# A change to a kernel

A Trainium2 kernel in raw Bass. Each change is traced through the code before it is run; then its result is given, and at the end why.

## The inputs

From the reference program:

~~~python
kernel_name = 'mk_vit_tower_postln_d2_tok_img1024_r4_f86a9c'
~~~

The reference program's inputs, by name, type and shape:

~~~text
x: float32 [32, 3, 96, 96]
L0_tok_W: float32 [256, 768]
L0_tok_b: float32 [256]
L0_tok_cls_token: float32 [1, 1, 256]
L0_tok_pos_embedding: float32 [1, 37, 256]
L0_attn_q_heads: float32 [256, 256]
L0_attn_k_heads: float32 [256, 256]
L0_attn_v_heads: float32 [256, 256]
L0_attn_output_proj: float32 [256, 256]
L0_ffn_Wr: float32 [8, 256]
L0_ffn_We: float32 [8, 256, 256]
L1_attn_w_q: float32 [16, 64, 256]
L1_attn_w_k: float32 [16, 64, 256]
L1_attn_w_v: float32 [16, 64, 256]
L1_attn_w_o: float32 [1024, 256]
L1_ffn_w_gate: float32 [1024, 256]
L1_ffn_w_up: float32 [1024, 256]
L1_ffn_w_down: float32 [256, 1024]
~~~

## The kernel

This version passes the check below. Parts that the changes do not touch are left out, as marked.

~~~python
from contextlib import ExitStack
import numpy as np
# ... lines 3 to 8 stand in the diff
ACT = mybir.ActivationFunctionType
AX = mybir.AxisListType
B, SIDE, PATCH, CH = 32, 96, 16, 3
PER_SIDE = SIDE // PATCH
S = PER_SIDE * PER_SIDE + 1
D = 256
PD = CH * PATCH * PATCH
IMG = 3
GT = IMG * S
NG = -(-B // IMG)
KP = PD // 128
KD = D // 128
H = 16
QUADS = 4
D0 = D // H
D1 = 64
W1 = H * D1
KO = W1 // 128
E = 8
CAP = int(S * 2 / E * 1.5) + 1
FF = 1024
KF = FF // 128
EPS = 1e-5
MASKED = -1e30
ROUND = 1.5 * 2.0 ** 23
def fillings(kind, numbers, ahead=0):
# ... lines 35 to 46 left out
FILLS = {k: [x for x, _, _ in A_SLOTS + B_SLOTS].count(k) for k in KINDS}
def vit_tower(nc, xp, consts, pos, cls, tokb, tokw, qk0w, v0w, o0w, wr, we, qk1w, v1w, o1w, wg, wu, wd, out):
    ctx = ExitStack()
    with ctx:
        def sb(name, shape, dt=F32):
            return ctx.enter_context(nc.sbuf_tensor(name, shape, dt))
        def sem(name):
            return ctx.enter_context(nc.semaphore(name))
# ... lines 55 to 63 left out
        ones = sb("ones", [128, 128])
        eps_t = sb("eps_t", [128, 1])
        mhalf = sb("mhalf", [128, 1])
        magic_t = sb("magic_t", [128, 1])
# ... lines 68 to 70 left out
        tokw_t = sb("tokw_t", [128, KP, D])
        qk0w_t = sb("qk0w_t", [128, KD, 2 * D])
# ... lines 73 to 83 stand in the diff
        down_q = wq[:, 2, :].rearrange("p (k n) -> p k n", k=KF)
        wabs = sb("wabs", [128, 3])
        wmean = sb("wmean", [128, 3])
        winv = sb("winv", [128, 3])
        gu_sq = sb("gu_sq", [128, 1])
        gu_size = sb("gu_size", [128, 1])
# ... lines 90 to 93 left out
        v0 = sb("v0", [GT, H, D0 + 1])
        nmax0 = sb("nmax0", [GT, H])
        p0 = sb("p0", [GT, H, GT])
        p0t = sb("p0t", [GT, H, GT])
        rsum0 = sb("rsum0", [GT, H])
        o0 = sb("o0", [GT, D])
# ... lines 100 to 105 stand in the diff
        top_atf = sb("top_atf", [GT, 2])
        first = sb("first", [GT, E])
        second = sb("second", [GT, E])
        chosen = sb("chosen", [GT, E], BF16)
# ... lines 110 to 113 left out
        gate1 = sb("gate1", [GT, E])
        gate2 = sb("gate2", [GT, E])
        gates = sb("gates", [GT, E])
# ... lines 117 to 131 stand in the diff
        hleast = sb("hleast", [GT, 1])
        hstep127 = sb("hstep127", [GT, 1])
        xscale = sb("xscale", [GT, 1])
# ... lines 135 to 154 stand in the diff
        lnv = sb("lnv", [GT, 4])
        rstd = sb("rstd", [GT, 4])
        banks = [ctx.enter_context(nc.psum_tensor(f"bank{i}", [128, 512], F32)) for i in range(8)]
# ... lines 158 to 164 stand in the diff
        tables_ready = sem("tables_ready")
        wabs_ready, wmean_ready = sem("wabs_ready"), sem("wmean_ready")
        winv_ready, gu_sq_ready, gu_size_ready = sem("winv_ready"), sem("gu_sq_ready"), sem("gu_size_ready")
        wclip, wround, wq_ready = sem("wclip"), sem("wround"), sem("wq_ready")
        wsum_full = sem("wsum_full")
        nmax_ready = [sem("nmax0_ready"), sem("nmax1_ready")]
        shifted = [sem("shifted0"), sem("shifted1")]
        probs = [sem("probs0"), sem("probs1")]
        rsum_ready = [sem("rsum0_ready"), sem("rsum1_ready")]
        ln_stats = [sem(f"ln_stats{i}") for i in range(4)]
        ln_var = [sem(f"ln_var{i}") for i in range(4)]
        ln_log = [sem(f"ln_log{i}") for i in range(4)]
        ln_rstd = [sem(f"ln_rstd{i}") for i in range(4)]
        h1_ready, h2_ready, h3_ready, out_ready = sem("h1_ready"), sem("h2_ready"), sem("h3_ready"), sem("out_ready")
        z1_ready, z2_ready = sem("z1_ready"), sem("z2_ready")
        top_ready, at_ready, atf_ready = sem("top_ready"), sem("at_ready"), sem("atf_ready")
        onehot_ready, chosen_ready, gap_ready, egap_ready = sem("onehot_ready"), sem("chosen_ready"), sem("gap_ready"), sem("egap_ready")
        esum_ready, share_ready = sem("esum_ready"), sem("share_ready")
        gate1_ready, gate2_ready = sem("gate1_ready"), sem("gate2_ready")
        xmax_ready, xstep_ready, xscale_ready = sem("xmax_ready"), sem("xstep_ready"), sem("xscale_ready")
        hstep127_ready, hleast_ready = sem("hstep127_ready"), sem("hleast_ready")
        xstep2_ready, hstep_ready = sem("xstep2_ready"), sem("hstep_ready")
        xr_ready, xq_ready = sem("xr_ready"), sem("xq_ready")
        relu_ready, relu2_ready, hid_ready = sem("relu_ready"), sem("relu2_ready"), sem("hid_ready")
        hmax_ready, hmax0_ready, hsize_ready, hscale_ready = sem("hmax_ready"), sem("hmax0_ready"), sem("hsize_ready"), sem("hscale_ready")
        ystep_ready = sem("ystep_ready")
        hidr0_ready, hidr_ready, hq_ready = sem("hidr0_ready"), sem("hidr_ready"), sem("hq_ready")
        def bank_of(stage, kind, u=0):
            slots, n, base = (A_SLOTS, A_BANKS, 0) if stage == "A" else (B_SLOTS, B_BANKS, A_BANKS)
            return banks[base + [x[:2] for x in slots].index((kind, u)) % n]
        def drained_when(kind, u, g):
# ... lines 196 to 199 left out
            if kind == "moe":
                return drained["moe"], E * g + 2 * u + 2
            if kind == "gu":
                return (relu_ready, hid_ready)[u % 2], 2 * g + u // 2 + 1
            return drained[kind], FILLS[kind] * g + u + 1
        def claim(pe, stage, kind, u, g):
            slots, n = (A_SLOTS, A_BANKS) if stage == "A" else (B_SLOTS, B_BANKS)
            at = [x[:2] for x in slots].index((kind, u))
            turn = g - slots[at][2]
            while True:
                at -= n
                if at < 0:
                    at, turn = at + len(slots), turn - 1
                k, v, ahead = slots[at]
                if not isinstance(g, int):
                    pe.wait_ge(*drained_when(k, v, turn + ahead))
                elif turn + ahead >= NG:
                    continue
                elif turn + ahead >= 0:
                    pe.wait_ge(*drained_when(k, v, turn + ahead))
# ... lines 220 to 224 left out
        def _(sp):
            sp.dma_start(cst[:, :], consts).then_inc(w_in["const"], 16)
            sp.dma_start(pos_t[:, :, :], pos).then_inc(w_in["const"], 16)
            sp.dma_start(cls_t[:, :], cls).then_inc(w_in["const"], 16)
            sp.dma_start(tokb_t[:, :], tokb).then_inc(w_in["const"], 16)
            sp.dma_start(tokw_t[:, :, :], tokw).then_inc(w_in["tok"], 16)
            sp.dma_start(x_in[:, :, :], xp[0]).then_inc(x_ready, 16)
# ... lines 232 to 247 stand in the diff
            with sp.Fori(1, NG - 1) as g:
                sp.wait_ge(full["tok"], g + 1)
                sp.dma_start(x_in[:, :, :], xp[g + 1]).then_inc(x_ready, 16)
# ... lines 251 to 253 left out
            sp.wait_ge(out_done, 16 * NG)
        @block.tensor
# ... lines 256 to 261 stand in the diff
                    pe.wait_ge(x_ready, 16 * g + 16)
                ps = bank_of("A", "tok")
                for m in halves:
                    for k in range(KP):
                        last = mm(ps[:, m * GT:(m + 1) * GT], tokw_t[:, k, m * 128:(m + 1) * 128], x_in[:, k, :],
                                  k == 0, k == KP - 1)
                if halves[-1] == KD - 1:
                    last.then_inc(full["tok"], 1)
            def project0(g):
                ps = claim(pe, "A", "qk0", 0, g)
                pe.wait_ge(drained["tok"], g + 1)
# ... lines 273 to 284 left out
            def scores0(g, j):
                ps = claim(pe, "A", "s0", j, g)
                if j == 0:
                    pe.wait_ge(drained["qk0"], g + 1)
# ... lines 289 to 293 left out
            def flip_probs(g, layer, j):
                ps = claim(pe, "AB"[layer], f"p{layer}", j, g)
                pe.wait_ge(probs[layer], QUADS * g + j + 1)
# ... lines 297 to 300 left out
            def mix0(g, j):
                if j == 0:
                    claim(pe, "A", "o0", 0, g)
                    pe.wait_ge(drained["v0"], g + 1)
                ps = bank_of("A", "o0")
                pe.wait_ge(drained["p0"], QUADS * g + j + 1)
# ... lines 307 to 310 left out
            def out0_flip(g):
                ps = claim(pe, "A", "t0", 0, g)
                pe.wait_ge(drained["o0"], g + 1)
                for k in range(KD):
                    last = nc.tensor.transpose(ps[:, k * GT:(k + 1) * GT], o0[:, k * 128:(k + 1) * 128], ident[0:GT, 0:GT])
                last.then_inc(full["t0"], 1)
            def out0(g):
                ps = claim(pe, "A", "y0", 0, g)
                pe.wait_ge(drained["t0"], g + 1)
# ... lines 320 to 324 left out
            def h1_flip(g):
# ... lines 326 to 329 left out
                last.then_inc(full["h1t"], 1)
            def route(g):
                ps = claim(pe, "A", "logit", 0, g)
                pe.wait_ge(drained["h1t"], g + 1)
                for k in range(KD):
                    last = mm(ps[0:GT, 0:E], h1t[:, k, :], wr_t[:, k, :], k == 0, k == KD - 1)
# ... lines 336 to 343 stand in the diff
                pe.wait_ge(chosen_ready, g + 1)
                mm(ps[0:GT, 0:E], before_b[:, :], chosen[:, :]).then_inc(full["place"], 1)
            def h2_flip(g):
                ps = claim(pe, "B", "h2t", 0, g)
# ... lines 348 to 350 left out
                last.then_inc(full["h2t"], 1)
            def project1(g, u):
                ps = claim(pe, "B", "qk1", u, g)
                if u == 0:
                    pe.wait_ge(drained["h2t"], g + 1)
                for m in range(4):
                    for k in range(KD):
                        c = (4 * u + m) * 128
                        last = mm(ps[:, m * GT:(m + 1) * GT], qk1w_t[:, k, c:c + 128], h2t[:, k, :], k == 0, k == KD - 1)
# ... lines 360 to 367 stand in the diff
                pe.wait_ge(drained["qk1"], 4 * g + 2 * (j // 2) + 2)
                mask(ps)
                r = slice(64 * (j % 2), 64 * (j % 2) + 64)
                for i in range(4):
                    t = 4 * (j // 2) + i
                    last = mm(ps[0:GT, i * GT:(i + 1) * GT], q1[r, t, :], k1[r, t, :], False, i == 3)
                last.then_inc(full["s1"], 1)
            def mix1(g, j):
                ps = claim(pe, "B", "o1", j, g)
                if j == 0:
                    pe.wait_ge(drained["v1"], 2 * g + 2)
                pe.wait_ge(drained["p1"], QUADS * g + j + 1)
# ... lines 380 to 382 left out
                last.then_inc(full["o1"], 1)
            def out1_flip(g, u):
                ps = claim(pe, "B", "t1", u, g)
                pe.wait_ge(drained["o1"], QUADS * g + 2 * u + 2)
                for i in range(4):
                    c = (4 * u + i) * 128
                    last = nc.tensor.transpose(ps[:, i * GT:(i + 1) * GT], o1[:, c:c + 128], ident[0:GT, 0:GT])
                last.then_inc(full["t1"], 1)
            def out1(g, half):
# ... lines 392 to 398 stand in the diff
                ps = claim(pe, "B", "xqt", 0, g)[:, :].bitcast(BF16)
                pe.wait_ge(xq_ready, g + 1)
                for k in range(KD):
                    last = nc.tensor.transpose(ps[:, k * 112:k * 112 + GT], xq[:, k * 128:(k + 1) * 128], ident_b[0:GT, 0:GT])
                last.then_inc(full["xqt"], 1)
            def gate_up(g, u):
                ps = claim(pe, "B", "gu", u, g)
                if u == 0:
                    pe.wait_ge(drained["xqt"], g + 1)
                    pe.wait_ge(wq_ready, 3)
# ... lines 409 to 412 left out
            def hq_flip(g, u):
                ps = claim(pe, "B", "hqt", u, g)[:, :].bitcast(BF16)
                pe.wait_ge(hq_ready, 2 * g + u + 1)
                for i in range(4):
                    c = (4 * u + i) * 128
                    last = nc.tensor.transpose(ps[:, i * 112:i * 112 + GT], hq[:, c:c + 128], ident_b[0:GT, 0:GT])
                last.then_inc(full["hqt"], 1)
            def down(g):
                ps = claim(pe, "B", "down", 0, g)
                pe.wait_ge(drained["hqt"], 2 * g + 2)
# ... lines 423 to 431 stand in the diff
                project0(g)
                values0(g)
                pe.wait_ge(tables_ready, 6)
                for j in range(QUADS):
                    scores0(g, j)
                for j in range(QUADS):
                    flip_probs(g, 0, j)
                for j in range(QUADS):
# ... lines 440 to 450 stand in the diff
                experts(g, 2)
                experts(g, 3)
                project0(g + 1)
                values0(g + 1)
# ... lines 455 to 462 stand in the diff
                project1(g, 3)
                values1(g, 0)
                for j in range(QUADS):
                    scores1(g, j)
                values1(g, 1)
                for j in range(QUADS):
# ... lines 469 to 483 left out
            def both(a, b, more=True):
# ... lines 485 to 534 left out
                project1(a, 2)
                down(b)
# ... lines 537 to 544 stand in the diff
            both(NG - 1, NG - 2, more=False)
            stage_b(NG - 1)
        @block.scalar
        def _(act):
            def copy(o, i, scale=1.0):
                return nc.scalar.activation(o, i, ACT.Copy, scale=scale)
            def rows(ps, n):
                return ps[:, 0:n * GT].rearrange("p (k t) -> p k t", k=n)
            def keep_qk0(g):
# ... lines 554 to 557 left out
                copy(k0[:, :, :], ps[:, 2:4, :]).then_inc(drained["qk0"], 1)
            def keep_v0(g):
                act.wait_ge(full["v0"], g + 1)
                ps = bank_of("A", "v0")
                copy(v0[:, :, 0:D0], ps[0:GT, 0:D].rearrange("p (h d) -> p h d", h=H)).then_inc(drained["v0"], 1)
            def exponentials(g, layer, j):
                act.wait_ge(shifted[layer], QUADS * g + j + 1)
                p = (p0, p1)[layer][:, 4 * j:4 * j + 4, :]
                nc.scalar.activation(p, p, ACT.Exp).then_inc(probs[layer], 1)
            def keep_flipped(g, layer, j):
# ... lines 568 to 576 stand in the diff
                dst = (q1, k1)[u % 2][:, 4 * (u // 2):4 * (u // 2) + 4, :]
                copy(dst, ps, D1 ** -0.5 if u % 2 == 0 else 1.0).then_inc(drained["qk1"], 1)
            def keep_v1(g, u):
# ... lines 580 to 585 stand in the diff
            def round_x(g):
                act.wait_ge(xscale_ready, g + 1)
                nc.scalar.activation(xr[:, :], h3[:, :], ACT.Identity, scale=xscale[:, :], bias=magic_t[0:GT, :]).then_inc(xr_ready, 1)
            def keep_xqt(g):
                act.wait_ge(full["xqt"], g + 1)
                ps = bank_of("B", "xqt")[:, :].bitcast(BF16)[:, 0:KD * 112].rearrange("p (k t) -> p k t", k=KD)
                copy(xqt[:, :, :], ps[:, :, 0:GT]).then_inc(drained["xqt"], 1)
            def relu_gate(g, half):
# ... lines 594 to 596 left out
                nc.scalar.activation(relu[:, half, :], bank_of("B", "gu", 2 * half)[0:GT, :], ACT.Relu).then_inc(relu_ready, 1)
                act.wait_ge(relu_ready, 2 * g + half + 1)
                nc.scalar.activation(relu[:, half, :], relu[:, half, :], ACT.Square).then_inc(relu2_ready, 1)
            def round_h1(g):
                act.wait_ge(hscale_ready, g + 1)
                nc.scalar.activation(hidr[:, 512:1024], hid[:, 1, :], ACT.Identity, scale=hscale[:, :],
                                     bias=magic_t[0:GT, :]).then_inc(hidr_ready, 1)
            def keep_hqt(g, u):
                act.wait_ge(full["hqt"], 2 * g + u + 1)
# ... lines 606 to 634 stand in the diff
                for j in range(QUADS):
                    exponentials(g, 1, j)
                keep_v1(g, 1)
# ... lines 638 to 644 stand in the diff
                relu_gate(g, 1)
                round_h1(g)
                keep_hqt(g, 0)
                keep_hqt(g, 1)
            def both(a, b, more=True):
# ... lines 650 to 655 left out
                for j in range(QUADS):
                    if j < 2:
                        keep_flipped(a, 0, 2 + j)
                    exponentials(b, 1, j)
# ... lines 660 to 669 stand in the diff
                if more:
                    keep_qk0(a + 1)
                relu_gate(b, 0)
# ... lines 673 to 679 stand in the diff
                keep_hqt(b, 0)
                keep_hqt(b, 1)
# ... lines 682 to 685 left out
            act.wait_ge(w_in["const"], 64)
# ... lines 687 to 694 left out
        def _(dve):
            def keep_h0t(g):
                dve.wait_ge(full["tok"], g + 1)
# ... lines 698 to 701 left out
                last.then_inc(drained["tok"], 1)
            def shift(g, layer, j):
                dve.wait_ge(full[f"s{layer}"], QUADS * g + j + 1)
                ps = bank_of("AB"[layer], f"s{layer}", j)[0:GT, 0:4 * GT].rearrange("p (h t) -> p h t", h=4)
                nm = (nmax0, nmax1)[layer][:, 4 * j:4 * j + 4]
                nc.vector.tensor_reduce(nm, ps, AX.X, ALU.max, negate=True).then_inc(nmax_ready[layer], 1)
                dve.wait_ge(nmax_ready[layer], QUADS * g + j + 1)
# ... lines 709 to 711 left out
                dve.wait_ge(shifted[layer], QUADS * g + j + 1)
            def normalise(g, layer, j, heads, width, dst):
                kind = f"o{layer}"
                per = FILLS[kind]
                dve.wait_ge(full[kind], per * g + j + 1)
                ps = bank_of("AB"[layer], kind, j)[0:GT, 0:heads * (width + 1)].rearrange("p (h d) -> p h d", h=heads)
                rs = (rsum0, rsum1)[layer][:, heads * j:heads * (j + 1)]
                nc.vector.reciprocal(rs, ps[:, :, width]).then_inc(rsum_ready[layer], 1)
                dve.wait_ge(rsum_ready[layer], per * g + j + 1)
                nc.vector.tensor_tensor(dst.rearrange("p (h d) -> p h d", h=heads), ps[:, :, 0:width],
                                        rs.unsqueeze(2).to_broadcast([GT, heads, width]), ALU.mult).then_inc(drained[kind], 1)
# ... lines 723 to 726 left out
                nc.vector.bn_aggr(mv[:, i, :], stats[:, i, :]).then_inc(ln_var[i], 1)
            def standardise(g, i, dst, src):
# ... lines 729 to 734 stand in the diff
            def norm0_back(g):
                standardise(g, 0, h1[:, :], bank_of("A", "y0")[0:GT, 0:D]).then_inc(h1_ready, 1)
            def choose(g):
                dve.wait_ge(full["logit"], g + 1)
                dve.nop(nofuse=True)
                lg = bank_of("A", "logit")[0:GT, 0:E]
# ... lines 741 to 743 left out
                nc.vector.max_index(top_at[:, :], top[:, :], lg).then_inc(drained["logit"], 1)
                nc.vector.tensor_tensor(gap[:, :], top[:, 1:2], top[:, 0:1], ALU.subtract).then_inc(gap_ready, 1)
                dve.wait_ge(drained["logit"], g + 1)
                nc.vector.tensor_copy(top_atf[:, :], top_at[:, 0:2]).then_inc(atf_ready, 1)
                dve.wait_ge(atf_ready, g + 1)
                nc.vector.tensor_scalar(first[:, :], iota, top_atf[:, 0:1], None, ALU.is_equal).then_inc(onehot_ready, 1)
                nc.vector.tensor_scalar(second[:, :], iota, top_atf[:, 1:2], None, ALU.is_equal).then_inc(onehot_ready, 1)
                dve.wait_ge(onehot_ready, 2 * g + 2)
                nc.vector.tensor_tensor(chosen[:, :], first[:, :], second[:, :], ALU.add).then_inc(chosen_ready, 1)
            def gate_sum(g):
                dve.wait_ge(egap_ready, g + 1)
                nc.vector.tensor_scalar(esum[:, :], egap[:, :], 1.0, None, ALU.add).then_inc(esum_ready, 1)
                nc.vector.scalar_tensor_tensor(gate1[:, :], second[:, :], egap[:, :], first[:, :], ALU.mult, ALU.add).then_inc(gate1_ready, 1)
            def gate_share(g):
                dve.wait_ge(esum_ready, g + 1)
                nc.vector.reciprocal(share[:, :], esum[:, :]).then_inc(share_ready, 1)
            def gate_softmax(g):
                dve.wait_ge(share_ready, g + 1)
                dve.wait_ge(gate1_ready, g + 1)
                nc.vector.tensor_scalar(gate2[:, :], gate1[:, :], share[:, :], None, ALU.mult).then_inc(gate2_ready, 1)
            def gate_keep(g):
                dve.wait_ge(full["place"], g + 1)
                dve.wait_ge(gate2_ready, g + 1)
                nc.vector.scalar_tensor_tensor(gates[:, :], bank_of("A", "place")[0:GT, 0:E], float(CAP), gate2[:, :],
                                               ALU.is_lt, ALU.mult).then_inc(drained["place"], 1)
            def add_experts(g, u):
                dve.wait_ge(full["moe"], 4 * g + u + 1)
                if u == 0:
                    dve.wait_ge(drained["place"], g + 1)
# ... lines 773 to 786 left out
                nc.vector.tensor_tensor(z1[:, :], bank_of("B", "y1")[0:GT, 0:D], h2[:, :], ALU.add).then_inc(drained["y1"], 1)
# ... lines 788 to 807 left out
            def h_least(g):
                dve.wait_ge(hstep_ready, g + 1)
                nc.vector.tensor_scalar(hstep127[:, :], hstep[:, :], 127.0 / EPS, None, ALU.mult).then_inc(hstep127_ready, 1)
                dve.wait_ge(hstep127_ready, g + 1)
                nc.vector.reciprocal(hleast[:, :], hstep127[:, :]).then_inc(hleast_ready, 1)
            def hidden(g, half):
                dve.wait_ge(full["gu"], 4 * g + 2 * half + 2)
                dve.wait_ge(relu2_ready, 2 * g + half + 1)
                nc.vector.tensor_tensor(hid[:, half, :], relu[:, half, :], bank_of("B", "gu", 2 * half + 1)[0:GT, :], ALU.mult).then_inc(hid_ready, 1)
                dve.wait_ge(hid_ready, 2 * g + half + 1)
                nc.vector.tensor_reduce(hmax[:, half:half + 1], hid[:, half, :], AX.X, ALU.max, apply_absolute_value=True).then_inc(hmax_ready, 1)
            def h_size0(g):
                dve.wait_ge(hmax_ready, 2 * g + 1)
                dve.wait_ge(hleast_ready, g + 1)
                nc.vector.tensor_scalar(hmax0[:, :], hmax[:, 0:1], 1.0 / 127.0, hleast[:, :], ALU.mult, ALU.max).then_inc(hmax0_ready, 1)
            def h_scale(g):
                dve.wait_ge(hmax_ready, 2 * g + 2)
                dve.wait_ge(hmax0_ready, g + 1)
                nc.vector.tensor_scalar(hsize[:, :], hmax[:, 1:2], 1.0 / 127.0, hmax0[:, :], ALU.mult, ALU.max).then_inc(hsize_ready, 1)
                dve.wait_ge(hsize_ready, g + 1)
                nc.vector.reciprocal(hscale[:, :], hsize[:, :]).then_inc(hscale_ready, 1)
            def round_h0(g):
                dve.wait_ge(hscale_ready, g + 1)
                nc.vector.tensor_scalar(hidr[:, 0:512], hid[:, 0, :], hscale[:, :], ROUND, ALU.mult, ALU.add).then_inc(hidr0_ready, 1)
            def y_step(g):
                nc.vector.scalar_tensor_tensor(ystep[:, :], hsize[:, :], hstep[:, :], wmean[0:GT, 2:3], ALU.mult, ALU.mult).then_inc(ystep_ready, 1)
            def quantise_h(g, half):
                c = slice(half * 512, half * 512 + 512)
                dve.wait_ge((hidr0_ready, hidr_ready)[half], g + 1)
                nc.vector.tensor_scalar(hq[:, c], hidr[:, c], ROUND, 127.0, ALU.subtract, ALU.min).then_inc(hq_ready, 1)
            def norm3(g):
                dve.wait_ge(full["down"], g + 1)
                dve.wait_ge(ystep_ready, g + 1)
                nc.vector.scalar_tensor_tensor(z2[:, :], bank_of("B", "down")[0:GT, 0:D], ystep[:, :], h3[:, :],
                                               ALU.mult, ALU.add).then_inc(drained["down"], 1)
                dve.wait_ge(drained["down"], g + 1)
                variance(g, 3, z2[:, :])
                if later(g):
                    dve.wait_ge(out_done, 16 * g)
                standardise(g, 3, res[:, :], z2[:, :]).then_inc(out_ready, 1)
            def stage_a(g):
# ... lines 849 to 880 stand in the diff
                x_step(g)
                x_scale(g)
# ... lines 883 to 894 left out
            def both(a, b, more=True):
                for j in range(2, QUADS):
                    shift(a, 0, j)
                for j in range(QUADS):
                    shift(b, 1, j)
                normalise(a, 0, 0, H, D0, o0[:, :])
# ... lines 901 to 909 stand in the diff
                gate_share(a)
                gate_softmax(a)
# ... lines 912 to 934 left out
                y_step(b)
                if more:
# ... lines 937 to 957 stand in the diff
                nc.vector.tensor_scalar(pos_t[:, k, 0:1], pos_t[:, k, 0:1], cls_t[:, k:k + 1], None, ALU.add).then_inc(posb_sum, 1)
            nc.vector.tensor_copy(ident_b[:, :], ident).then_inc(tables_ready, 1)
            nc.vector.tensor_copy(mask_b[:, :, :], mask_f.unsqueeze(1).to_broadcast([GT, 4, GT])).then_inc(tables_ready, 1)
            nc.vector.tensor_copy(before_b[:, :], before_f).then_inc(tables_ready, 1)
            nc.vector.memset(eps_t[:, :], EPS).then_inc(tables_ready, 1)
# ... lines 963 to 972 stand in the diff
            both(NG - 1, NG - 2, more=False)
            stage_b(NG - 1)
        @block.gpsimd
        def _(pool):
            def deviation(g, i):
                pool.wait_ge(ln_var[i], g + 1)
                pool.nop(nofuse=True)
# ... lines 980 to 996 stand in the diff
def kernel(**inputs):
# ... lines 998 to 1000 left out
    def rows(w, k):
        return np.ascontiguousarray(w.reshape(k, 128, -1).transpose(1, 0, 2))
# ... lines 1003 to 1024 left out
    qk1 = np.concatenate([pair(q, 0), pair(k, 0), pair(q, 1), pair(k, 1)], 1)
    data = {
        "xp": xp, "consts": consts,
        "pos": a["L0_tok_pos_embedding"].reshape(S, KD, 128).transpose(2, 1, 0),
        "cls": a["L0_tok_cls_token"].reshape(KD, 128).T,
        "tokb": a["L0_tok_b"].reshape(KD, 128).T,
        "tokw": rows(a["L0_tok_W"].T, KP),
        "qk0w": rows(qk0, KD),
# ... lines 1033 to 1042 stand in the diff
    }
    nc = _bacc.Bacc("TRN2", target_bir_lowering=False, num_devices=1)
# ... lines 1045 to 1053 left out
~~~

## The check

Each version is built for the chip and then run in the instruction-level simulator with its race detector on. The run must end, and the outputs must be finite and agree with the reference within bounds. A version can fail by a data race, a semaphore race, a deadlock, NaN or inf, wrong values, a read of memory that it has not written, or a refusal by the build. The simulator fills memory that was never written with NaN and refuses most reads of bytes that still belong to an earlier tile.

## Change 1, to the kernel above

~~~diff
--- before.py
+++ after.py
@@ -3,6 +3,7 @@
 import concourse.bass as bass
 from concourse import mybir
 F32 = mybir.dt.float32
+F32R = mybir.dt.float32r
 BF16 = mybir.dt.bfloat16
 U32 = mybir.dt.uint32
 ALU = mybir.AluOpType
@@ -73,11 +74,13 @@
         v0w_t = sb("v0w_t", [128, KD, D])
         o0w_t = sb("o0w_t", [128, KD, D])
         wr_t = sb("wr_t", [128, KD, E])
-        we_t = sb("we_t", [128, KD, E * D])
         qk1w_t = sb("qk1w_t", [128, KD, 2 * W1])
-        v1w_t = sb("v1w_t", [128, KD, W1])
-        o1w_t = sb("o1w_t", [128, KO, D])
-        wff = sb("wff", [128, 3, 2048])
+        we_part = [sb(f"we_{x}", [128, KD * E * D], F32R) for x in ("hi", "lo")]
+        v1w_part = [sb(f"v1w_{x}", [128, KD * W1], F32R) for x in ("hi", "lo")]
+        o1w_part = [sb(f"o1w_{x}", [128, KO * D], F32R) for x in ("hi", "lo")]
+        we_hi, we_lo = [w[:, :].rearrange("p (k n) -> p k n", k=KD) for w in we_part]
+        v1w_hi, v1w_lo = [w[:, :].rearrange("p (k n) -> p k n", k=KD) for w in v1w_part]
+        o1w_hi, o1w_lo = [w[:, :].rearrange("p (k n) -> p k n", k=KO) for w in o1w_part]
         wq = sb("wq", [128, 3, 2048], BF16)
         gate_q = wq[:, 0, :].rearrange("p (k n) -> p k n", k=KD)
         up_q = wq[:, 1, :].rearrange("p (k n) -> p k n", k=KD)
@@ -100,6 +103,8 @@
         o0t = sb("o0t", [128, KD, GT])
         h1 = sb("h1", [GT, D])
         h1t = sb("h1t", [128, KD, GT])
+        h1t_hi = sb("h1t_hi", [128, KD, GT], F32R)
+        h1t_lo = sb("h1t_lo", [128, KD, GT], F32R)
         logit = sb("logit", [GT, E])
         top = sb("top", [GT, 8])
         top_at = sb("top_at", [GT, 8], U32)
@@ -117,15 +122,28 @@
         acc = sb("acc", [GT, D])
         h2 = sb("h2", [GT, D])
         h2t = sb("h2t", [128, KD, GT])
-        q1 = sb("q1", [128, 8, GT])
-        k1 = sb("k1", [128, 8, GT])
-        v1 = sb("v1", [GT, H, D1 + 1])
+        h2t_hi = sb("h2t_hi", [128, KD, GT], F32R)
+        h2t_lo = sb("h2t_lo", [128, KD, GT], F32R)
+        space1 = sb("space1", [128, 2 * H * GT + H * (D1 + 1) + W1 + 2 * 8 * GT])
+        at = 0
+        p1 = space1[0:GT, at:at + H * GT].rearrange("p (h t) -> p h t", h=H)
+        at += H * GT
+        p1t = space1[0:GT, at:at + H * GT].rearrange("p (h t) -> p h t", h=H)
+        at += H * GT
+        v1 = space1[0:GT, at:at + H * (D1 + 1)].rearrange("p (h d) -> p h d", h=H)
+        at += H * (D1 + 1)
+        o1 = space1[0:GT, at:at + W1]
+        at += W1
+        q1 = space1[:, at:at + 8 * GT].rearrange("p (k t) -> p k t", k=8)
+        at += 8 * GT
+        k1 = space1[:, at:at + 8 * GT].rearrange("p (k t) -> p k t", k=8)
+        we_raw = space1[:, 0:4096]
+        v1w_raw = space1[:, 4096:6144]
+        up_raw = space1[:, 0:2048]
         nmax1 = sb("nmax1", [GT, H])
-        p1 = sb("p1", [GT, H, GT])
-        p1t = sb("p1t", [GT, H, GT])
         rsum1 = sb("rsum1", [GT, H])
-        o1 = sb("o1", [GT, W1])
-        o1t = sb("o1t", [128, KO, GT])
+        o1t_hi = sb("o1t_hi", [128, KO, GT], F32R)
+        o1t_lo = sb("o1t_lo", [128, KO, GT], F32R)
         z1 = sb("z1", [GT, D])
         h3 = sb("h3", [GT, D])
         xmax = sb("xmax", [GT, 1])
@@ -135,20 +153,25 @@
         xstep = sb("xstep", [GT, 1])
         xstep2 = sb("xstep2", [GT, 1])
         hstep = sb("hstep", [GT, 1])
-        xr = sb("xr", [GT, D])
+        space2 = sb("space2", [128, 4096])
+        relu = space2[0:GT, 0:1024].rearrange("p (u n) -> p u n", u=2)
+        hid = space2[0:GT, 1024:2048].rearrange("p (u n) -> p u n", u=2)
+        hidr = space2[0:GT, 2048:3072]
+        hq = space2[0:GT, 3072:3584].bitcast(BF16)
+        xr = space2[0:GT, 3584:3840]
+        z2 = space2[0:GT, 3840:4096]
+        o1w_raw = space2[:, 0:2048]
+        gate_raw = space2[:, 2048:4096]
+        down_raw = space2[:, 0:2048]
+        ff_raw = (gate_raw, up_raw, down_raw)
         xq = sb("xq", [GT, D], BF16)
         xqt = sb("xqt", [128, KD, GT], BF16)
-        relu = sb("relu", [GT, 2, 512])
-        hid = sb("hid", [GT, 2, 512])
-        hidr = sb("hidr", [GT, FF])
         hmax = sb("hmax", [GT, 2])
         hmax0 = sb("hmax0", [GT, 1])
         hsize = sb("hsize", [GT, 1])
         hscale = sb("hscale", [GT, 1])
         ystep = sb("ystep", [GT, 1])
-        hq = sb("hq", [GT, FF], BF16)
         hqt = sb("hqt", [128, KF, GT], BF16)
-        z2 = sb("z2", [GT, D])
         res = sb("res", [GT, D])
         stats = sb("stats", [GT, 4, 6])
         mv = sb("mv", [GT, 4, 2])
@@ -158,7 +181,9 @@
         full = {k: sem("full_" + k) for k in KINDS}
         drained = {k: sem("drained_" + k) for k in KINDS if k not in ("s0", "s1", "y0", "gu")}
         w_in = {k: sem("in_" + k) for k in
-                ["const", "tok", "l0", "moe", "qk1", "v1", "o1", "ff"]}
+                ["const", "tok", "l0", "wr", "we", "qk1", "v1", "o1", "gate", "up", "down"]}
+        part_hi, part_lo = sem("part_hi"), sem("part_lo")
+        h1t_parts, h2t_parts, t1_hi = sem("h1t_parts"), sem("h2t_parts"), sem("t1_hi")
         x_ready = sem("x_ready")
         out_done = sem("out_done")
         posb_sum = sem("posb_sum")
@@ -232,16 +257,18 @@
             sp.dma_start(qk0w_t[:, :, :], qk0w).then_inc(w_in["l0"], 16)
             sp.dma_start(v0w_t[:, :, :], v0w).then_inc(w_in["l0"], 16)
             sp.dma_start(o0w_t[:, :, :], o0w).then_inc(w_in["l0"], 16)
-            sp.dma_start(wr_t[:, :, :], wr).then_inc(w_in["moe"], 16)
-            sp.dma_start(we_t[:, :, :], we).then_inc(w_in["moe"], 16)
+            sp.dma_start(wr_t[:, :, :], wr).then_inc(w_in["wr"], 16)
+            sp.dma_start(we_raw, we).then_inc(w_in["we"], 16)
             sp.wait_ge(full["tok"], 1)
             sp.dma_start(x_in[:, :, :], xp[1]).then_inc(x_ready, 16)
-            sp.dma_start(wff[:, 0, :], wg).then_inc(w_in["ff"], 16)
-            sp.dma_start(wff[:, 1, :], wu).then_inc(w_in["ff"], 16)
-            sp.dma_start(wff[:, 2, :], wd).then_inc(w_in["ff"], 16)
+            sp.dma_start(gate_raw, wg).then_inc(w_in["gate"], 16)
+            sp.dma_start(v1w_raw, v1w).then_inc(w_in["v1"], 16)
+            sp.dma_start(o1w_raw, o1w).then_inc(w_in["o1"], 16)
             sp.dma_start(qk1w_t[:, :, :], qk1w).then_inc(w_in["qk1"], 16)
-            sp.dma_start(v1w_t[:, :, :], v1w).then_inc(w_in["v1"], 16)
-            sp.dma_start(o1w_t[:, :, :], o1w).then_inc(w_in["o1"], 16)
+            sp.wait_ge(part_lo, 2)
+            sp.dma_start(up_raw, wu).then_inc(w_in["up"], 16)
+            sp.wait_ge(part_lo, 6)
+            sp.dma_start(down_raw, wd).then_inc(w_in["down"], 16)
             def store(g):
                 sp.wait_ge(out_ready, g + 1)
                 sp.dma_start(out[g], res[:, :]).then_inc(out_done, 16)
@@ -256,6 +283,10 @@
         def _(pe):
             def mm(o, l, r, first=True, last=True):
                 return nc.tensor.matmul(o, l, r, start=first, stop=last)
+            def mm_parts(o, l_hi, l_lo, r_hi, r_lo, first, last):
+                mm(o, l_hi, r_hi, first, False)
+                mm(o, l_hi, r_lo, False, False)
+                return mm(o, l_lo, r_hi, False, last)
             def embed(g, halves=(0, 1)):
                 if halves[0] == 0:
                     claim(pe, "A", "tok", 0, g)
@@ -336,8 +367,12 @@
                 last.then_inc(full["logit"], 1)
             def experts(g, u):
                 ps = claim(pe, "A", "moe", u, g)
+                if u == 0:
+                    pe.wait_ge(h1t_parts, g + 1)
+                c = slice(u * 512, (u + 1) * 512)
                 for k in range(KD):
-                    last = mm(ps[0:GT, :], h1t[:, k, :], we_t[:, k, u * 512:(u + 1) * 512], k == 0, k == KD - 1)
+                    last = mm_parts(ps[0:GT, :], h1t_hi[:, k, :], h1t_lo[:, k, :], we_hi[:, k, c], we_lo[:, k, c],
+                                    k == 0, k == KD - 1)
                 last.then_inc(full["moe"], 1)
             def places(g):
                 ps = claim(pe, "A", "place", 0, g)
@@ -360,8 +395,12 @@
                 last.then_inc(full["qk1"], 1)
             def values1(g, u):
                 ps = claim(pe, "B", "v1", u, g)
+                if u == 0:
+                    pe.wait_ge(h2t_parts, g + 1)
+                c = slice(u * 512, (u + 1) * 512)
                 for k in range(KD):
-                    last = mm(ps[0:GT, :], h2t[:, k, :], v1w_t[:, k, u * 512:(u + 1) * 512], k == 0, k == KD - 1)
+                    last = mm_parts(ps[0:GT, :], h2t_hi[:, k, :], h2t_lo[:, k, :], v1w_hi[:, k, c], v1w_lo[:, k, c],
+                                    k == 0, k == KD - 1)
                 last.then_inc(full["v1"], 1)
             def scores1(g, j):
                 ps = claim(pe, "B", "s1", j, g)
@@ -392,7 +431,8 @@
                 ps = claim(pe, "B", "y1", 0, g) if half == 0 else bank_of("B", "y1")
                 pe.wait_ge(drained["t1"], 2 * g + half + 1)
                 for k in range(4 * half, 4 * half + 4):
-                    last = mm(ps[0:GT, 0:D], o1t[:, k, :], o1w_t[:, k, :], k == 0, k == KO - 1)
+                    last = mm_parts(ps[0:GT, 0:D], o1t_hi[:, k, :], o1t_lo[:, k, :], o1w_hi[:, k, :], o1w_lo[:, k, :],
+                                    k == 0, k == KO - 1)
                 if half:
                     last.then_inc(full["y1"], 1)
             def xq_flip(g):
@@ -423,9 +463,9 @@
                 for k in range(KF):
                     last = mm(ps[0:GT, 0:D], hqt[:, k, :], down_q[:, k, :], k == 0, k == KF - 1)
                 last.then_inc(full["down"], 1)
-            def sum_sizes():
-                pe.wait_ge(wabs_ready, 3)
-                mm(bank_of("B", "xqt")[:, 0:3], ones[:, :], wabs[:, :]).then_inc(wsum_full, 1)
+            def sum_sizes(i, n):
+                pe.wait_ge(wabs_ready, i + n)
+                mm(bank_of("B", "s1")[:, i:i + n], ones[:, :], wabs[:, i:i + n]).then_inc(wsum_full, 1)
             def stage_a(g):
                 embed(g)
                 pe.wait_ge(w_in["l0"], 48)
@@ -440,11 +480,12 @@
                     mix0(g, j)
                 out0_flip(g)
                 out0(g)
-                sum_sizes()
+                sum_sizes(0, 2)
                 h1_flip(g)
-                pe.wait_ge(w_in["moe"], 32)
                 embed(g + 1)
+                pe.wait_ge(w_in["wr"], 16)
                 route(g)
+                pe.wait_ge(part_lo, 4)
                 experts(g, 0)
                 places(g)
                 experts(g, 1)
@@ -455,8 +496,8 @@
                 scores0(g + 1, 0)
                 scores0(g + 1, 1)
                 h2_flip(g)
+                sum_sizes(2, 1)
                 pe.wait_ge(w_in["qk1"], 16)
-                pe.wait_ge(wmean_ready, 1)
                 for u in range(3):
                     project1(g, u)
             def stage_b(g):
@@ -537,8 +578,8 @@
             pe.wait_ge(w_in["const"], 64)
             pe.wait_ge(w_in["tok"], 16)
             stage_a(0)
-            pe.wait_ge(w_in["v1"], 16)
-            pe.wait_ge(w_in["o1"], 16)
+            pe.wait_ge(part_lo, 6)
+            pe.wait_ge(wmean_ready, 2)
             both(1, 0)
             with pe.Fori(2, NG - 1) as g:
                 both(g, g - 1)
@@ -568,9 +609,9 @@
                 act.wait_ge(full[f"p{layer}"], QUADS * g + j + 1)
                 ps = bank_of("AB"[layer], f"p{layer}", j)
                 copy((p0t, p1t)[layer][:, 4 * j:4 * j + 4, :], rows(ps, 4)[0:GT]).then_inc(drained[f"p{layer}"], 1)
-            def keep_rows(g, stage, kind, dst, n, u=0, per=1):
-                act.wait_ge(full[kind], per * g + u + 1)
-                copy(dst, rows(bank_of(stage, kind, u), n)).then_inc(drained[kind], 1)
+            def keep_o0t(g):
+                act.wait_ge(full["t0"], g + 1)
+                copy(o0t[:, :, :], rows(bank_of("A", "t0"), KD)).then_inc(drained["t0"], 1)
             def keep_qk1(g, u):
                 act.wait_ge(full["qk1"], 4 * g + u + 1)
                 ps = rows(bank_of("B", "qk1", u), 4)
@@ -580,6 +621,16 @@
                 act.wait_ge(full["v1"], 2 * g + u + 1)
                 ps = bank_of("B", "v1", u)
                 copy(v1[:, 8 * u:8 * u + 8, 0:D1], ps[0:GT, :].rearrange("p (h d) -> p h d", h=8)).then_inc(drained["v1"], 1)
+            def keep_flipped_rows(g, stage, kind, dst, hi):
+                act.wait_ge(full[kind], g + 1)
+                ps = rows(bank_of(stage, kind), KD)
+                copy(dst, ps)
+                copy(hi, ps).then_inc(drained[kind], 1)
+            def keep_o1t_hi(g, u):
+                act.wait_ge(full["t1"], 2 * g + u + 1)
+                copy(o1t_hi[:, 4 * u:4 * u + 4, :], rows(bank_of("B", "t1", u), 4)).then_inc(t1_hi, 1)
+            def weight_hi(w_hi, raw, c):
+                copy(w_hi[:, c], raw[:, c]).then_inc(part_hi, 1)
             def gap_exp(g):
                 act.wait_ge(gap_ready, g + 1)
                 nc.scalar.activation(egap[:, :], gap[:, :], ACT.Exp).then_inc(egap_ready, 1)
@@ -606,29 +657,35 @@
                 ps = bank_of("B", "hqt", u)[:, :].bitcast(BF16)[:, 0:4 * 112].rearrange("p (k t) -> p k t", k=4)
                 copy(hqt[:, 4 * u:4 * u + 4, :], ps[:, :, 0:GT]).then_inc(drained["hqt"], 1)
             def ternary_round(i):
-                if i == 0:
-                    act.wait_ge(winv_ready, 1)
-                nc.scalar.activation(wff[:, i, :], wff[:, i, :], ACT.Identity, scale=winv[:, i:i + 1], bias=magic_t[:, :]).then_inc(wround, 1)
+                act.wait_ge(winv_ready, 1 + i // 2)
+                nc.scalar.activation(ff_raw[i], ff_raw[i], ACT.Identity, scale=winv[:, i:i + 1], bias=magic_t[:, :]).then_inc(wround, 1)
             def stage_a(g):
                 keep_qk0(g)
                 keep_v0(g)
+                act.wait_ge(w_in["we"], 16)
                 for j in range(QUADS):
                     exponentials(g, 0, j)
+                    weight_hi(we_part[0], we_raw, slice(1024 * j, 1024 * j + 1024))
                 for j in range(QUADS):
                     keep_flipped(g, 0, j)
-                keep_rows(g, "A", "t0", o0t[:, :, :], KD)
-                keep_rows(g, "A", "h1t", h1t[:, :, :], KD)
+                act.wait_ge(w_in["v1"], 16)
+                weight_hi(v1w_part[0], v1w_raw, slice(0, 2048))
+                keep_o0t(g)
+                act.wait_ge(w_in["o1"], 16)
+                weight_hi(o1w_part[0], o1w_raw, slice(0, 2048))
+                keep_flipped_rows(g, "A", "h1t", h1t[:, :, :], h1t_hi[:, :, :])
                 ternary_round(0)
                 gap_exp(g)
                 ternary_round(1)
-                ternary_round(2)
                 keep_qk0(g + 1)
                 keep_v0(g + 1)
-                keep_rows(g, "B", "h2t", h2t[:, :, :], KD)
+                keep_flipped_rows(g, "B", "h2t", h2t[:, :, :], h2t_hi[:, :, :])
+                act.wait_ge(part_lo, 5)
                 for u in range(3):
                     keep_qk1(g, u)
                 exponentials(g + 1, 0, 0)
                 exponentials(g + 1, 0, 1)
+                ternary_round(2)
             def stage_b(g):
                 keep_qk1(g, 3)
                 keep_v1(g, 0)
@@ -638,7 +695,7 @@
                 for j in range(QUADS):
                     keep_flipped(g, 1, j)
                 for u in range(2):
-                    keep_rows(g, "B", "t1", o1t[:, 4 * u:4 * u + 4, :], 4, u, 2)
+                    keep_o1t_hi(g, u)
                 round_x(g)
                 keep_xqt(g)
                 relu_gate(g, 0)
@@ -660,10 +717,10 @@
                 keep_v1(b, 1)
                 for j in range(QUADS):
                     keep_flipped(b, 1, j)
-                keep_rows(a, "A", "t0", o0t[:, :, :], KD)
-                keep_rows(b, "B", "t1", o1t[:, 0:4, :], 4, 0, 2)
-                keep_rows(b, "B", "t1", o1t[:, 4:8, :], 4, 1, 2)
-                keep_rows(a, "A", "h1t", h1t[:, :, :], KD)
+                keep_o0t(a)
+                keep_o1t_hi(b, 0)
+                keep_o1t_hi(b, 1)
+                keep_flipped_rows(a, "A", "h1t", h1t[:, :, :], h1t_hi[:, :, :])
                 gap_exp(a)
                 round_x(b)
                 keep_xqt(b)
@@ -673,7 +730,7 @@
                 relu_gate(b, 1)
                 if more:
                     keep_v0(a + 1)
-                keep_rows(a, "B", "h2t", h2t[:, :, :], KD)
+                keep_flipped_rows(a, "B", "h2t", h2t[:, :, :], h2t_hi[:, :, :])
                 round_h1(b)
                 keep_qk1(a, 0)
                 keep_qk1(a, 1)
@@ -729,6 +786,14 @@
                 dve.wait_ge(ln_var[i], g + 1)
                 dve.wait_ge(ln_rstd[i], g + 1)
                 return nc.vector.tensor_scalar(dst, src, mv[:, i, 0:1], rstd[:, i:i + 1], ALU.subtract, ALU.mult)
+            def o1t_low(g, u):
+                dve.wait_ge(t1_hi, 2 * g + u + 1)
+                c = slice(4 * u, 4 * u + 4)
+                ps = bank_of("B", "t1", u)[:, 0:4 * GT].rearrange("p (k t) -> p k t", k=4)
+                nc.vector.tensor_tensor(o1t_lo[:, c, :], ps, o1t_hi[:, c, :].bitcast(F32), ALU.subtract).then_inc(drained["t1"], 1)
+            def weight_lo(number, parts, raw, c):
+                dve.wait_ge(part_hi, number)
+                nc.vector.tensor_tensor(parts[1][:, c], raw[:, c], parts[0][:, c].bitcast(F32), ALU.subtract).then_inc(part_lo, 1)
             def norm0_front(g):
                 dve.wait_ge(full["y0"], g + 1)
                 variance(g, 0, bank_of("A", "y0")[0:GT, 0:D])
@@ -849,32 +914,41 @@
                 keep_h0t(g)
                 for j in range(QUADS):
                     shift(g, 0, j)
-                ternary_sums()
+                    weight_lo(j + 1, we_part, we_raw, slice(1024 * j, 1024 * j + 1024))
+                ternary_sum(0, "gate")
+                ternary_sum(1, "up")
                 normalise(g, 0, 0, H, D0, o0[:, :])
                 norm0_front(g)
-                ternary_sizes()
+                ternary_sizes(0, 2)
                 norm0_back(g)
+                weight_lo(5, v1w_part, v1w_raw, slice(0, 2048))
+                nc.vector.memset(v1[:, :, D1:D1 + 1], 1.0)
+                weight_lo(6, o1w_part, o1w_raw, slice(0, 2048))
                 choose(g)
                 gate_sum(g)
                 gate_share(g)
                 gate_softmax(g)
                 keep_h0t(g + 1)
-                ternary_clip(0)
                 gate_keep(g)
-                ternary_clip(1)
+                ternary_keep(0)
                 for u in range(4):
                     add_experts(g, u)
                 norm1_front(g)
                 norm1_back(g)
+                ternary_sum(2, "down")
                 shift(g + 1, 0, 0)
                 shift(g + 1, 0, 1)
-                ternary_clip(2)
-                dve.wait_ge(gu_size_ready, 1)
+                ternary_keep(1)
+                ternary_sizes(2, 1)
             def stage_b(g):
                 for j in range(QUADS):
                     shift(g, 1, j)
-                for j in range(QUADS):
+                for j in range(2):
                     normalise(g, 1, j, 4, D1, o1[:, 256 * j:256 * j + 256])
+                o1t_low(g, 0)
+                for j in range(2, QUADS):
+                    normalise(g, 1, j, 4, D1, o1[:, 256 * j:256 * j + 256])
+                o1t_low(g, 1)
                 norm2_front(g)
                 norm2_back(g)
                 x_max(g)
@@ -901,9 +975,11 @@
                 for j in range(2):
                     normalise(b, 1, j, 4, D1, o1[:, 256 * j:256 * j + 256])
                 norm0_front(a)
+                o1t_low(b, 0)
                 for j in range(2, 4):
                     normalise(b, 1, j, 4, D1, o1[:, 256 * j:256 * j + 256])
                 norm0_back(a)
+                o1t_low(b, 1)
                 choose(a)
                 norm2_front(b)
                 gate_sum(a)
@@ -937,21 +1013,24 @@
                     shift(a + 1, 0, 0)
                     shift(a + 1, 0, 1)
                 norm3(b)
-            def ternary_sums():
-                dve.wait_ge(w_in["ff"], 48)
-                for i in range(3):
-                    nc.vector.tensor_reduce(wabs[:, i:i + 1], wff[:, i, :], AX.X, ALU.add, apply_absolute_value=True).then_inc(wabs_ready, 1)
-            def ternary_sizes():
-                dve.wait_ge(wsum_full, 1)
-                nc.vector.tensor_scalar(wmean[:, :], bank_of("B", "xqt")[:, 0:3], 1.0 / (D * FF), EPS, ALU.mult, ALU.max).then_inc(wmean_ready, 1)
-                dve.wait_ge(wmean_ready, 1)
-                nc.vector.reciprocal(winv[:, :], wmean[:, :]).then_inc(winv_ready, 1)
-                nc.vector.tensor_tensor(gu_sq[:, :], wmean[:, 0:1], wmean[:, 0:1], ALU.mult).then_inc(gu_sq_ready, 1)
-                dve.wait_ge(gu_sq_ready, 1)
-                nc.vector.tensor_tensor(gu_size[:, :], gu_sq[:, :], wmean[:, 1:2], ALU.mult).then_inc(gu_size_ready, 1)
-            def ternary_clip(i):
+            def ternary_sum(i, name):
+                dve.wait_ge(w_in[name], 16)
+                nc.vector.tensor_reduce(wabs[:, i:i + 1], ff_raw[i], AX.X, ALU.add, apply_absolute_value=True).then_inc(wabs_ready, 1)
+            def ternary_sizes(i, n):
+                c = slice(i, i + n)
+                dve.wait_ge(wsum_full, 1 + i // 2)
+                nc.vector.tensor_scalar(wmean[:, c], bank_of("B", "s1")[:, c], 1.0 / (D * FF), EPS, ALU.mult, ALU.max).then_inc(wmean_ready, 1)
+                dve.wait_ge(wmean_ready, 1 + i // 2)
+                nc.vector.reciprocal(winv[:, c], wmean[:, c]).then_inc(winv_ready, 1)
+                if i == 0:
+                    nc.vector.tensor_tensor(gu_sq[:, :], wmean[:, 0:1], wmean[:, 0:1], ALU.mult).then_inc(gu_sq_ready, 1)
+                    dve.wait_ge(gu_sq_ready, 1)
+                    nc.vector.tensor_tensor(gu_size[:, :], gu_sq[:, :], wmean[:, 1:2], ALU.mult).then_inc(gu_size_ready, 1)
+            def ternary_keep(i):
                 dve.wait_ge(wround, i + 1)
-                nc.vector.tensor_scalar(wff[:, i, :], wff[:, i, :], ROUND + 1.0, ROUND - 1.0, ALU.min, ALU.max).then_inc(wclip, 1)
+                nc.vector.tensor_scalar(ff_raw[i], ff_raw[i], ROUND + 1.0, ROUND - 1.0, ALU.min, ALU.max).then_inc(wclip, 1)
+                dve.wait_ge(wclip, i + 1)
+                nc.vector.tensor_scalar(wq[:, i, :], ff_raw[i], ROUND, None, ALU.subtract).then_inc(wq_ready, 1)
             dve.wait_ge(w_in["const"], 64)
             for k in range(KD):
                 nc.vector.tensor_scalar(pos_t[:, k, 1:S], pos_t[:, k, 1:S], tokb_t[:, k:k + 1], None, ALU.add).then_inc(posb_sum, 1)
@@ -963,10 +1042,11 @@
             nc.vector.memset(magic_t[:, :], ROUND).then_inc(tables_ready, 1)
             nc.vector.memset(mhalf[:, :], -0.5).then_inc(tables_ready, 1)
             nc.vector.memset(v0[:, :, D0:D0 + 1], 1.0)
-            nc.vector.memset(v1[:, :, D1:D1 + 1], 1.0)
             nc.vector.memset(ones[:, :], 1.0)
             dve.wait_ge(posb_sum, 2 * KD)
             stage_a(0)
+            dve.wait_ge(gu_size_ready, 1)
+            ternary_keep(2)
             both(1, 0)
             with dve.Fori(2, NG - 1) as g:
                 both(g, g - 1)
@@ -980,17 +1060,22 @@
                 nc.gpsimd.tensor_scalar(lnv[:, i:i + 1], mv[:, i, 1:2], EPS, None, ALU.add).then_inc(ln_log[i], 1)
                 pool.wait_ge(ln_log[i], g + 1)
                 nc.gpsimd.tensor_tensor(rstd[:, i:i + 1], lnv[:, i:i + 1], mhalf[0:GT, :], ALU.pow).then_inc(ln_rstd[i], 1)
+            def low_part(g, kind, lo, hi, whole, ready):
+                pool.wait_ge(drained[kind], g + 1)
+                nc.gpsimd.tensor_tensor(lo[:, :, :], whole[:, :, :], hi[:, :, :].bitcast(F32), ALU.subtract).then_inc(ready, 1)
+            def turn(a, b):
+                deviation(a, 0)
+                low_part(a, "h1t", h1t_lo, h1t_hi, h1t, h1t_parts)
+                if b is not None:
+                    deviation(b, 2)
+                deviation(a, 1)
+                low_part(a, "h2t", h2t_lo, h2t_hi, h2t, h2t_parts)
+                if b is not None:
+                    deviation(b, 3)
             pool.wait_ge(tables_ready, 6)
-            deviation(0, 0)
-            deviation(0, 1)
-            for i in range(3):
-                pool.wait_ge(wclip, i + 1)
-                nc.gpsimd.tensor_scalar(wq[:, i, :], wff[:, i, :], ROUND, None, ALU.subtract).then_inc(wq_ready, 1)
+            turn(0, None)
             with pool.Fori(1, NG) as g:
-                deviation(g, 0)
-                deviation(g - 1, 2)
-                deviation(g, 1)
-                deviation(g - 1, 3)
+                turn(g, g - 1)
             deviation(NG - 1, 2)
             deviation(NG - 1, 3)
 _ORDER = ["xp", "consts", "pos", "cls", "tokb", "tokw", "qk0w", "v0w", "o0w", "wr", "we", "qk1w", "v1w", "o1w", "wg", "wu", "wd"]
@@ -1033,10 +1118,10 @@
         "v0w": rows(a["L0_attn_v_heads"].T, KD),
         "o0w": rows(a["L0_attn_output_proj"].T, KD),
         "wr": rows(a["L0_ffn_Wr"].T, KD),
-        "we": rows(a["L0_ffn_We"].transpose(1, 0, 2).reshape(D, E * D), KD),
+        "we": rows(a["L0_ffn_We"].transpose(1, 0, 2).reshape(D, E * D), KD).reshape(128, -1),
         "qk1w": rows(qk1, KD),
-        "v1w": rows(a["L1_attn_w_v"].transpose(2, 0, 1).reshape(D, W1), KD),
-        "o1w": rows(a["L1_attn_w_o"], KO),
+        "v1w": rows(a["L1_attn_w_v"].transpose(2, 0, 1).reshape(D, W1), KD).reshape(128, -1),
+        "o1w": rows(a["L1_attn_w_o"], KO).reshape(128, -1),
         "wg": rows(a["L1_ffn_w_gate"].T, KD).reshape(128, -1),
         "wu": rows(a["L1_ffn_w_up"].T, KD).reshape(128, -1),
         "wd": rows(a["L1_ffn_w_down"].T, KF).reshape(128, -1),
~~~

### Trace

**1. Hunks.**
- `F32R` is added. `we_t`, `v1w_t`, `o1w_t` and `wff` go. Hi/lo F32R parts replace the first three.
- `h1t_hi/lo`, `h2t_hi/lo` and `o1t_hi/lo` are new.
- `space1` holds p1, p1t, v1, o1, q1, k1, aliased by `we_raw`, `v1w_raw`, `up_raw`.
- `space2` holds relu, hid, hidr, hq, xr, z2, aliased by `o1w_raw`, `gate_raw`, `down_raw`.
- Semaphores: `w_in` is split; `part_hi`, `part_lo`, `h1t_parts`, `h2t_parts`, `t1_hi` are new.
- SP: reordered loads, with waits on `part_lo` 2 and 6.
- PE: `mm_parts`; `sum_sizes(i, n)` into the s1 bank; the `wmean_ready` wait moves.
- ACT: hi copies, and the third ternary round later. DVE: lo subtractions, `drained["t1"]`, ternary work in two rounds. Pool: `low_part`, no more wq.
- Host: three weights flattened to [128, -1].

**2. Layout.** GT = 111, H*GT = 1776. In `space1`: p1 0–1776, p1t 1776–3552, v1 3552–4592, o1 4592–5616, q1 5616–6504, k1 6504–7392. The declared size is 3552+1040+1024+1776 = 7392, which matches. `v1w_raw` ends at 6144, inside it. In `space2`, hq takes 512 words, 1024 bf16 after the bitcast; z2 ends at 4096.

**3. Space.** Removed words: 14336 + 8280 + 4096 = 26712. Added: 16384 + 888 + 7392 + 1776 + 4096 = 30536. Growth is about 15 KB per partition. The printed tensors with estimates for the hidden ones come to about 198 KiB, against the roughly 208 KiB the Trainium skill's SBUF page gives as usable. The exact total cannot be formed.

**4. Does `up` overwrite live `we_raw`?** It covers 0–2048, chunks j = 0 and 1. SP waits `part_lo` 2. DVE raises 2 after `weight_lo(2)`, which waited `part_hi` 2, so both ACT and DVE have read those columns. `down_raw` covers `o1w_raw`; `sp.wait_ge(part_lo, 6)` follows the o1w subtraction. Both are ordered.

**5. Does the moved v1 memset hit raw weights?** Its strided columns lie in 3552–4592, over we chunk 3 and the head of v1w. DVE's own reads precede it on its FIFO. ACT's reads of both were waited through `part_hi` 4 and 5. The mix1 reader on PE comes after `pe.wait_ge(part_lo, 6)`, raised by a later DVE instruction.

**6. Who first writes the other aliases?** q1 overlaps v1w up to 6144: ACT waits `part_lo` 5 before `keep_qk1`. p1 overlaps `up_raw`: DVE's `shift(0,1,j)` follows `ternary_keep(1)` on DVE. p1t is written by ACT after full p1, downstream of that shift. o1 is written by DVE later still. xr overlaps gate: `round_x(0)` waits `xscale_ready`, raised by DVE after keep(0). relu overlaps down: it needs full gu, and `gate_up` waits `wq_ready` 3, raised after keep(2) read `down_raw`.

**7. Start-up cycle?**
- DVE j=0: shift raises shifted 1; ACT exponentials, then hi 1; DVE lo 1. Through j=3 this alternates without a loop. `ternary_sum(1,"up")` needs SP, which needs `part_lo` 2, already raised.
- ACT then copies the flipped p0, v1w and o1w. PE `sum_sizes(0,2)` waits `wabs_ready` 2, raised before normalise. `ternary_sizes(0,2)` gives winv 1; ACT rounds 0 and 1.
- `sum_sizes(2,1)` waits `wabs_ready` 3, after `norm1_back`; SP sent `down` after `part_lo` 6, raised before choose. DVE `ternary_sizes(2,1)` gives winv 2, ACT rounds 2, DVE keep(2) sees wround 3. No cycle.

**8. PSUM bank of the sums.** The `wmean_ready` wait before `project1` is gone, so can h2t or qk1 0–2 land in the s1 bank before DVE reads column 2? The slot table is left out. `claim` wraps by `at + len(slots)`, so bank reuse stays consistent only when the slot count is a multiple of the bank count. B kinds count qk1 4, v1 2, s1 4, p1 4, o1 4, t1 2, y1, xqt, gu 4, hqt 2, h2t, down = 30. A kinds count 21. With eight banks, 3 and 5 fit. Taking the order that the drains suggest (qk1_3, v1_0, s1_0–3, v1_1, p1, o1, t1, y1, xqt, gu, h2t, qk1_0, qk1_1, hqt, qk1_2, down), s1_0 is index 2, bank 2; h2t is 23, bank 3; qk1_0 is bank 4; qk1_1 bank 0; qk1_2 at 28 bank 3. xqt, at 18, is bank 3, which explains the old wait. So s1 looks free, and `pe.wait_ge(wmean_ready, 2)` precedes stage B. This rests on an inferred table.

**9. `has_written`.** The second sum starts a fresh group in that bank after the first was read (`wabs_ready` 3 is later on DVE). Only bits are cleared. `mm_parts` sets start only on the first product at k=0; the remaining ones accumulate.

**10. Hi/lo buffer reuse.** ACT rewrites `h1t_hi` for g+1 after full h1t g+1; PE issued that flip after `experts(g)`, which waited `h1t_parts` g+1, so Pool's reads are done too. h2t follows the same chain through values1. For t1, ACT raises `t1_hi`, DVE then reads the same bank and raises `drained["t1"]`. ACT and DVE never read it together, and claims now cover both.

**11. New steady-state cycle?** `o1t_low(b,0)` sits before normalise 2, so out1_flip 0 must not need it: it waits `drained["o1"]` 4g+2 only, and its claim five slots back is o1_0 or earlier on that order. ACT does both `keep_o1t_hi` before h1t, so low 1 is fed. Pool's `turn`: norm0 of a, h1t low, norm2 of b, norm1 of a, h2t low, norm3 of b, matching DVE's order. On trip 1 and the last trip, low_part h2t needs only ACT's h2t copy, which precedes norm3. PE's middle section is unprinted.

**12. Legality and values.** DVE's t1 subtraction has one PSUM and one SBUF input. Pool touches only SBUF. Every F32R operand is written as F32R by ACT, DVE or Pool, and moving widths are 512 and 256. The Trainium skill does not say more about float32r operand rules. Three of four cross products are kept; the dropped lo·lo is tiny. Flattened [128, k*n] weights match the rearranged views.

**13. Weighing.** No printed line yields a fault. The riskiest new access is DVE's read of the s1 bank while PE runs `project1`; the slot arithmetic closes it. The v1 memset over raw weights closes on `weight_lo(5)` waiting `part_hi` 5. Residual risk: hidden slot order, float32r rules and SBUF total. The forecast is a pass.

Verdict before the run: it passes the check (chance of passing: 80 in 100).

### Result

The version failed with a data race.

~~~text
RaceCondition: Single-core race (core 0)
WRITE(space1) without proper synchronization with prior op READ(space1) which is DVE instruction #38, but this WRITE is only synchronized with DVE instructions through #35.
Prior Instruction I-2077 : DVE TensorTensor wait:S[part_hi]>=5 out=[dt.float32r@v1w_lo_set:[[2048, 128], [1, 2048]]] in=[dt.float32@space1_set+4096:[[7392, 128], [1, 2048]], dt.float32@v1w_hi_set:[[2048, 128], [1, 2048]]] op=AluOpType.subtract  update:S[part_lo]++1
Current Instruction I-2078 : DVE Memset out=[dt.float32@space1_set+3616:[[7392, 111], [65, 16]]] mode=Const constant=1065353216 
~~~

## Trying a fix

The message pairs I-2077, the DVE subtraction of `weight_lo(5, v1w_part, v1w_raw, slice(0, 2048))`, reading `space1` words 4096 to 6143, with I-2078, the `v1` memset. The memset starts at 3552 + 64 = 3616 and steps 65 words 16 times, ending at 4591, so its last columns lie in `v1w_raw`. `part_hi` orders only the ACT reads; nothing makes DVE wait for its own read, and DVE is synchronised only through #35, short of #38. Moving the memset to just behind `weight_lo(5, ...)`, over aliased storage, set this off. The repair must supply completion of the subtractions: `part_lo` 5 covers the fifth and the earlier one on words 3072 to 4095. Moving the memset would still need an ordering wait. The other printed aliases show a wait chain.

~~~diff
--- before.py
+++ after.py
@@ -923,4 +923,5 @@
                 norm0_back(g)
                 weight_lo(5, v1w_part, v1w_raw, slice(0, 2048))
+                dve.wait_ge(part_lo, 5)
                 nc.vector.memset(v1[:, :, D1:D1 + 1], 1.0)
                 weight_lo(6, o1w_part, o1w_raw, slice(0, 2048))
~~~

The wait makes the memset follow both raw-weight reads it overlaps. All five increments come from earlier DVE instructions and the sixth follows the wait, so no cycle or count error arises, and space is unchanged. PE still gets the ones through `part_lo` 6. A second fault may have been hidden: the left-out slot table decides whether the sums keep the s1 bank to themselves, and the float32r products have not yet been shown accurate. A pass is the likelier outcome. Chance of passing: 80 in 100.

The patched version passed the check.

The run confirms that a DVE wait on `part_lo` 5 before the memset removes the race and that no hidden fault fails this check; the patched version was not run on a chip. The wait is a true order and cures the fault. "Moving the memset would still need an ordering wait" need not mean an added wait: behind `choose(g)`, its `dve.wait_ge(atf_ready, g + 1)` already supplies it.

## Why change 1 failed

The rule, from the message: a write over bytes that an earlier compute instruction of the same engine reads needs a wait, or an explicit drain, that shows that read complete. Before the change, `v1` had its own storage, so the memset overlapped no weights.

For a chip, the Trainium skill's VectorE page reports stale data when a VectorE instruction reads what the one before it wrote, and its TensorE page calls VectorE's queue strict FIFO. A write after a read is a different case, so harm on a chip is left open here.

The trace in hindsight. Step 5 found the right memset and the right overlap, then closed it with "DVE's own reads precede it on its FIFO". That took issue order for completion order. Looking for a DVE wait on `part_lo` 5 before the memset would have shown none; `dve.wait_ge(part_hi, number)` runs before the subtraction and only orders ACT's copy. Step 13 repeated the error by closing the memset on `part_hi` 5, and its "No printed line yields a fault" is false for that reason.

Step 6 closes `p1` over `up_raw` in the same way, "follows `ternary_keep(1)` on DVE". The conclusion holds for another reason: `ternary_sizes(2, 1)` makes DVE wait for `wmean_ready` 2, raised by a DVE instruction later than `ternary_keep(1)`'s read.

The word counts in steps 2 and 3 recount correctly (7392; 26712 removed, 30536 added).

To carry over. When separate buffers are merged into one space, check every pair of accesses by VectorE that now overlap and of which at least one is a write, writes after reads included, for an explicit drain of VectorE between them or a wait on a semaphore that the earlier instruction or a later compute instruction of that engine raises, either directly or through another engine that waited for it. VectorE's queue order does not satisfy this race detector for such a pair, nor does a wait on another engine's increment that does not depend on the earlier instruction.
